# A change to a kernel

A Trainium2 kernel in raw Bass for eight cores. Each change is traced through the code before it is run; then its result is given, and at the end why.

## The inputs

From the reference program:

~~~python
kernel_name = 'mk_hybrid_d1_jaxref_1024_1efda0'
~~~

The reference program's inputs, by name, type and shape, before any split over the cores:

~~~text
L0_attn_a_z: float32 [8, 2048, 1024]
L0_attn_a_wq: float32 [1024, 64]
L0_attn_a_wk: float32 [1024, 64]
L0_attn_a_wv: float32 [1024, 64]
L0_attn_a_fcq_w: float32 [64, 1024]
L0_attn_a_fcq_b: float32 [1024]
L0_attn_a_fck_w: float32 [64, 1024]
L0_attn_a_fck_b: float32 [1024]
L0_attn_a_fcv_w: float32 [64, 1024]
L0_attn_a_fcv_b: float32 [1024]
L0_attn_a_fco_w: float32 [1024, 1024]
L0_attn_a_fco_b: float32 [1024]
L0_attn_b_w_qkv: float32 [1024, 3072]
L0_attn_b_w_proj: float32 [1024, 1024]
L0_attn_b_b_proj: float32 [1024]
L0_ffn_w1: float32 [1024, 4096]
L0_ffn_b1: float32 [4096]
L0_ffn_w2: float32 [4096, 1024]
L0_ffn_b2: float32 [1024]
~~~

## The kernel

This version passes the check below. Parts that the changes do not touch are left out, as marked.

~~~python
import numpy as np
from contextlib import ExitStack
import concourse.bass as bass
import concourse.mybir as mybir
F32 = mybir.dt.float32
BF16 = mybir.dt.bfloat16
AF = mybir.ActivationFunctionType
ALU = mybir.AluOpType
AX = mybir.AxisListType
T = 2048
D = 1024
QW = 512
NT = 4
KC = 16
NPAIR = 8
EPS = 1e-5
NSLOT = 6
def prologue():
    for c in range(8):
        yield "prep", 1, 0, c
    yield "stat", 1, 0
    for t in range(NT):
# ... lines 23 to 32 left out
def ka_units(c):
    for t in range(NT):
        yield "ka", c, t
        if t:
            yield "kan", c, t - 1
    yield "kan", c, NT - 1
    yield "qa", 0, c
    yield "qan", 0, c
def lagged(units, norms, lag):
    for i, un in enumerate(units):
        yield un
        if i >= lag:
            yield norms[i - lag]
    yield from norms[max(0, len(units) - lag):]
def kb_units(t):
    yield from lagged([("kb", t, c) for c in range(8)],
                      [("kbn", t, c) for c in range(8)], 3)
def qb_units(t, lo=0):
    yield from lagged([("qb", t, c) for c in range(lo, 8)],
                      [("qbn", t, c) for c in range(8)], 3 - lo)
def down_units(u, lo, hi):
    for i in range(lo, hi):
        yield "down", u, i // 4, i % 4
        if u < NT and i % 4 == 3:
            yield "prep", 3, u, i // 4
def spread(slots, lo, hi, units):
    units = list(units)
    n = len(units)
    for i, un in enumerate(units):
        slots[lo + i * (hi - lo) // n].append(un)
def next_q(slots, u):
    if u < 3:
        for c in range(7):
            slots[8 * c + 10].append(("qa", u + 1, c))
            slots[8 * c + 12].append(("qan", u + 1, c))
    if u and u <= 3:
        slots[2].insert(0, ("qa", u, 7))
        slots[3].insert(0, ("qan", u, 7))
def fill_first():
    s = [[] for _ in range(64)]
    for c in range(1, 8):
        spread(s, 8 * c - 8, 8 * c - 2, ka_units(c))
    spread(s, 1, 60, (("fvo", c, h) for c in range(8) for h in range(2)))
    s[61].append(("abias",))
    next_q(s, 0)
    return s
# ... lines 79 to 122 left out
        yield "vb", 3, i
    yield from qb_units(3)
    yield "bstart",
def fill_b(v):
    u = v - 1
    s = [[] for _ in range(64)]
    if u < 4:
        return s
    carry = list(down_units(u - 1, 22, 32)) if u > 4 else []
    spread(s, 0, 2, carry[:2])
    spread(s, 2, 10, (("proj", u, e) for e in range(8)))
    for e in range(8):
        s[2 + e + 1].append(("prep", 2, u, e))
    s[11].append(("stat", 2, u))
    spread(s, 13, 17, (("apply", 2, u, c) for c in range(8)))
    spread(s, 10, 19, carry[2:])
    s[20].extend(("up", u, i) for i in range(32))
    spread(s, 21, 64, down_units(u, 0, 22))
    return s
def tail():
    u = 7
    yield "rcp", 63, 0
    yield "rcp", 63, 1
    yield "nrm", 63
    yield from down_units(6, 22, 26)
    for e in range(8):
        yield "proj", u, e
        yield "prep", 2, u, e
    yield from down_units(6, 26, 28)
    yield "stat", 2, u
    yield from down_units(6, 28, 32)
    for c in range(8):
        yield "apply", 2, u, c
    for i in range(32):
        yield "up", u, i
    yield from down_units(u, 0, 32)
def order_of_work():
    yield from prologue()
    for u in range(8):
        slots = fill_first() if u == 0 else fill_a(u) if u < 4 else fill_b(u)
        for g in range(64):
            yield "att", u, g // 8, g % 8
            p = 8 * u + g // 8 - 1
            if p >= 0 and p != 31 and g % 8 < 2:
                yield "rcp", p, g % 8
            if p >= 0 and p != 31 and g % 8 == 2:
                yield "nrm", p
            yield from slots[g]
        if u == 3:
            yield "rcp", 31, 0
            yield "rcp", 31, 1
            yield "nrm", 31
            yield from between()
    yield from tail()
NORMS = ("kan", "qan", "kbn", "qbn")
def build():
    nc = bass.Bass("TRN2", target_bir_lowering=False)
    xT = nc.dram_tensor("xT", [D, T], F32, kind="ExternalInput").ap()
    wqk_d = nc.dram_tensor("wqk", [128, 1024], F32, kind="ExternalInput").ap()
    wv_d = nc.dram_tensor("wv", [128, 512], F32, kind="ExternalInput").ap()
    fcqk_d = nc.dram_tensor("fcqk", [128, 1024], F32, kind="ExternalInput").ap()
    fcvt_d = nc.dram_tensor("fcvt", [128, 512], F32, kind="ExternalInput").ap()
    fco_d = nc.dram_tensor("fco", [4, 128, 2048], F32, kind="ExternalInput").ap()
    wproj_d = nc.dram_tensor("wproj", [4, 128, 2048], F32, kind="ExternalInput").ap()
    wqkv_d = nc.dram_tensor("wqkv", [12, 128, 2048], F32, kind="ExternalInput").ap()
    w1_d = nc.dram_tensor("w1", [16, 128, 2048], F32, kind="ExternalInput").ap()
    w2_d = nc.dram_tensor("w2", [16, 128, 2048], F32, kind="ExternalInput").ap()
    bias_d = nc.dram_tensor("biascols", [128, 80], F32, kind="ExternalInput").ap()
    yT = nc.dram_tensor("yT", [D, T], F32, kind="ExternalOutput").ap()
    wqkv_b = nc.dram_tensor("wqkv_b", [12, 128, 2048], BF16, kind="Internal").ap()
    w1_b = nc.dram_tensor("w1_b", [16, 128, 2048], BF16, kind="Internal").ap()
    w2_b = nc.dram_tensor("w2_b", [16, 128, 2048], BF16, kind="Internal").ap()
    ka_h = nc.dram_tensor("ka_h", [8, 128, T], BF16, kind="Internal").ap()
    kb_h = nc.dram_tensor("kb_h", [8, 128, T], BF16, kind="Internal").ap()
    vb_h = nc.dram_tensor("vb_h", [8, 128, T], BF16, kind="Internal").ap()
    qb_h = nc.dram_tensor("qb_h", [4, 8, 128, QW], BF16, kind="Internal").ap()
    xs_h = nc.dram_tensor("xs_h", [4, 128, 4096], F32, kind="Internal").ap()
    work = list(order_of_work())
    with ExitStack() as ctx:
        def sbt(nm, shp, dt):
            return ctx.enter_context(nc.sbuf_tensor(nm, shp, dt))
        def pst(nm, shp, dt):
            return ctx.enter_context(nc.psum_tensor(nm, shp, dt))
        def sem(nm):
            return ctx.enter_context(nc.semaphore(nm))
        XR = sbt("XR", [128, 2 * 4096], F32)
        HF = sbt("HID", [128, 8192], F32)
        WR = sbt("WR", [128, NSLOT * 2048], BF16)
        PRJ = sbt("PRJ", [128, 8192], BF16)
        XN = sbt("XN", [128, 4096], BF16)
        XN3 = sbt("XN3", [128, 4096], BF16)
        XSQ = sbt("XSQ", [128, 4096], BF16)
        OT = sbt("OT", [128, 2 * 4096], BF16)
        PB = sbt("PB", [128, 4 * 1024], BF16)
        QT = sbt("QT", [128, 4096], BF16)
        ST = sbt("ST", [128, 4096], BF16)
        KB = sbt("KB", [128, 3 * 2048], BF16)
        VR = sbt("VR", [128, 2 * 2048], BF16)
        MEAN = sbt("MEAN", [128, 512], F32)
        RSTD = sbt("RSTD", [128, 512], F32)
        TMP = sbt("TMP", [128, 1024], F32)
        ZC = sbt("ZC", [128, 512], F32)
        OC = sbt("OC", [128, 512], F32)
        NSQ = sbt("NSQ", [128, 3072], BF16)
        bcols = sbt("bcols", [128, 80], F32)
        ones = sbt("ones", [128, 128], BF16)
        epsb = sbt("epsb", [128, 1], F32)
        BV = sbt("BV", [128, 16], BF16)
        BVF = sbt("BVF", [128, 8], F32)
        ABIAS = sbt("ABIAS", [128, 8], F32)
        KM = sbt("KM", [128, 32], F32)
        KX = sbt("KX", [128, 8], F32)
        KMB = sbt("KMB", [128, 32], F32)
        KXB = sbt("KXB", [128, 8], F32)
        QXA = sbt("QXA", [128, 32], F32)
        QX = sbt("QX", [128, 32], F32)
        EB = sbt("EB", [128, 16], F32)
        EBB = sbt("EBB", [128, 32], F32)
        S0 = pst("S0", [128, 1024], F32)
        S1 = pst("S1", [128, 1024], F32)
        SB = (S0, S1)
        PO = pst("PO", [128, 512], F32)
        PZ = pst("PZ", [128, 512], F32)
        F0 = pst("F0", [128, 512], F32)
        F1 = pst("F1", [128, 512], F32)
        FB = (F0, F1)
        QK64 = VR[:, 0:2048]
        VL = VR[:, 2048:3072]
        FCQK = VR[:, 3072:4096]
        WQK = XN3[:, 0:1024]
        WV = XN3[:, 1024:1536]
        FCV = XN3[:, 2048:3072]
        HID = HF[:, :].bitcast(BF16)
        def b_col(base, c):
            return bcols[:, base + c:base + c + 1]
        def xtile(u):
            if u in (-2, -1):
                return HF[:, (u + 2) * 4096:(u + 2) * 4096 + 4096]
            return XR[:, (u % 2) * 4096:(u % 2) * 4096 + 4096]
        def xch(ln, c):
            k, u = ln
            v = u - 4 if k == 1 and u >= 2 else u
            return xtile(v)[:, c * 512:c * 512 + 512]
        def xnch(ln, c):
            k, u = ln
            if k == 1:
                base = XN if u % 2 == 0 else OT
            else:
                base = XN if k == 2 or u == 3 else XN3
            return base[:, c * 512:c * 512 + 512]
        def chunk(buf, c, n=512):
            return buf[:, c * n:c * n + n]
        def kbuf(p):
            return KB[:, (p % 3) * 2048:(p % 3) * 2048 + 2048]
        def vbuf(p):
            return VR[:, (p % 2) * 2048:(p % 2) * 2048 + 2048]
        def otile(u, c):
            return OT[:, (u % 2) * 4096 + c * 512:(u % 2) * 4096 + c * 512 + 512]
        bank_of, turn_of = {}, {}
        turns = [0, 0]
        open_bank, last_bank = None, 1
        def take(key, b):
            bank_of[key], turn_of[key] = b, turns[b]
            turns[b] += 1
        for un in work:
            kind = un[0]
            if kind in ("att", "prep", "apply", "bstart", "rcp", "nrm"):
# ... lines 290 to 311 left out
        for un in work:
# ... lines 313 to 322 left out
        for un in work:
# ... lines 324 to 339 left out
        def block(name):
            o = (block_no[name] % NSLOT) * 2048
            return WR[:, o:o + 2048]
        s_const = sem("const_set")
# ... lines 344 to 355 left out
        s_full = [sem("bank%d_full" % i) for i in range(2)]
        s_free = [sem("bank%d_read" % i) for i in range(2)]
        s_s = sem("scores_done")
        s_e = sem("exp_done")
        s_pv = sem("pv_done")
        s_oz = sem("oz_copied")
# ... lines 362 to 375 left out
        s_vl = [sem("v_loaded%d" % i) for i in range(2)]
        s_ql = [sem("q_loaded%d" % c) for c in range(8)]
        s_st = [sem("st_spilled%d" % c) for c in range(8)]
        def nslot(kind, i):
            return 2 + i % 4 if kind[1] == "b" else i % 2
        def nturn(kind, i):
            return i // (4 if kind[1] == "b" else 2) + 1
        def full(key):
            return s_full[bank_of[key]], turn_of[key] + 1
        def freed(key):
            return s_free[bank_of[key]], turn_of[key] + 1
        def bank(key):
            return FB[bank_of[key]]
        def k_loads(p):
            return p // 3 + 1 - (3, 3, 2)[p % 3]
        def v_loads(p):
            return (p - 32) // 2 + 1
        def pe_take(pe, key):
            if turn_of[key]:
                pe.wait_ge(s_free[bank_of[key]], turn_of[key])
            return FB[bank_of[key]]
        def pe_block(pe, name):
            if name[0] == "fco":
                pe.wait_ge(s_fco, 16 * 4)
            else:
                n = block_no[name]
                pe.wait_ge(s_w[n % NSLOT],
                           16 * (n // NSLOT) + (0 if n % NSLOT < 4 else 16))
            return block(name)
        def pe_scores(pe, s):
            p, kc = s // 16, s % 16
            u, c = p // 8, p % 8
            if kc == 0:
                if u == 0:
                    pe.wait_ge(*freed(("ka", c, 3)))
                else:
                    pe.wait_ge(s_kl[p % 3], 16 * k_loads(p))
                if u < 4:
                    pe.wait_ge(*freed(("qa", u, c)))
                else:
                    pe.wait_ge(s_ql[c], 16 * (u - 3))
            if s >= 2:
                pe.wait_ge(s_e, s - 1)
            ps = SB[s % 2]
            kt = kbuf(p)[:, kc * 128:kc * 128 + 128]
            qt = chunk(QT, c)
            pe.matmul(ps[:, 0:512], kt[0:64, :], qt[0:64, :], start=True, stop=True,
                      tile_position=(0, 0))
            pe.matmul(ps[:, 512:1024], kt[64:128, :], qt[64:128, :], start=True,
                      stop=True, tile_position=(64, 0)).then_inc(s_s, 1)
        def pe_values(pe, s):
            p, kc = s // 16, s % 16
            first, last = kc == 0, kc == KC - 1
            pe.wait_ge(s_e, s + 1)
            if first and p:
                pe.wait_ge(s_oz, 2 * p)
            if first and p >= 32:
                pe.wait_ge(s_vl[p % 2], 16 * v_loads(p))
            pb = PB[:, (s % 4) * 1024:(s % 4) * 1024 + 1024]
            if p < 32:
                v0 = v1 = VL[:, kc * 64:kc * 64 + 64]
            else:
                v0 = vbuf(p)[:, kc * 128:kc * 128 + 64]
                v1 = vbuf(p)[:, kc * 128 + 64:kc * 128 + 128]
            pe.matmul(PO[0:64, :], v0, pb[:, 0:512], start=first, stop=last,
                      tile_position=(0, 0))
            pe.matmul(PO[64:128, :], v1, pb[:, 512:1024], start=first, stop=last,
                      tile_position=(0, 64))
            pe.matmul(PZ[0:64, :], ones[:, 0:64], pb[:, 0:512], start=first, stop=last,
                      tile_position=(0, 0))
            pe.matmul(PZ[64:128, :], ones[:, 0:64], pb[:, 512:1024], start=first,
                      stop=last, tile_position=(0, 64)).then_inc(s_pv, 1)
        def pe_program(pe):
            pe.wait_ge(s_const, 3)
            for un in work:
                kind = un[0]
                if kind == "att":
                    s = 2 * (64 * un[1] + 8 * un[2] + un[3])
                    if s in (0, 512):
                        pe_scores(pe, s)
                        pe_scores(pe, s + 1)
                    if s + 2 not in (512, 1024):
                        pe_scores(pe, s + 2)
                        pe_scores(pe, s + 3)
                    pe_values(pe, s)
                    pe_values(pe, s + 1)
                elif kind == "stat":
                    ln = un[1:]
                    n = ln_no[ln]
                    ps = pe_take(pe, un + (0,))
                    for c in range(8):
                        pe.wait_ge(s_xb, 8 * n + c + 1)
                        t = pe.matmul(ps[:, :], ones[:, :], xnch(ln, c), start=(c == 0),
                                      stop=(c == 7))
                    t.then_inc(s_full[bank_of[un + (0,)]], 1)
                    ps = pe_take(pe, un + (1,))
                    pe.wait_ge(s_sq, 8 * n + 8)
                    for c in range(8):
                        t = pe.matmul(ps[:, :], ones[:, :], chunk(XSQ, c),
                                      start=(c == 0), stop=(c == 7))
                    t.then_inc(s_full[bank_of[un + (1,)]], 1)
                elif kind == "zqk":
                    t0 = un[1]
# ... lines 479 to 481 left out
                    for c in range(8):
                        pe.wait_ge(s_ap, 16 * ln_no[1, t0] + 2 * c + 2)
                        t = pe.matmul(ps[:, :], chunk(WQK, c, 128), xnch((1, t0), c),
                                      start=(c == 0), stop=(c == 7))
                    t.then_inc(s_full[bank_of[un]], 1)
                elif kind == "zv":
                    ps = pe_take(pe, un)
                    for j in range(4):
                        for c in range(8):
                            t = pe.matmul(ps[:, j * 64:j * 64 + 64],
                                          xnch((1, un[1]), c)[:, j * 128:j * 128 + 128],
                                          chunk(WV, c, 64), start=(c == 0),
                                          stop=(c == 7))
                    t.then_inc(s_full[bank_of[un]], 1)
                elif kind == "ka":
                    c, t0 = un[1:]
                    ps = pe_take(pe, un)
                    pe.wait_ge(*freed(("zqk", t0)))
                    pe.matmul(ps[:, :], chunk(FCQK, c, 128)[64:128, :],
                              chunk(QK64, t0)[64:128, :], start=True, stop=True,
                              tile_position=(64, 0)).then_inc(s_full[bank_of[un]], 1)
                elif kind == "qa":
                    u, c = un[1:]
                    ps = pe_take(pe, un)
                    pe.wait_ge(*freed(("zqk", u)))
                    pe.matmul(ps[:, :], chunk(FCQK, c, 128)[0:64, :],
                              chunk(QK64, u)[0:64, :], start=True, stop=True,
                              tile_position=(0, 0)).then_inc(s_full[bank_of[un]], 1)
                elif kind in NORMS:
                    i = norm_no[un]
                    ps = pe_take(pe, un)
                    pe.wait_ge(s_nsq[nslot(un[0], i)], nturn(un[0], i))
                    pe.matmul(ps[:, :], ones[:, :], chunk(NSQ, nslot(un[0], i)), start=True,
                              stop=True).then_inc(s_full[bank_of[un]], 1)
                elif kind == "fvo":
                    c, h = un[1:]
                    w = pe_block(pe, ("fco", c // 2))
                    ps = pe_take(pe, un)
                    o = (c % 2) * 1024 + h * 512
                    pe.matmul(ps[:, :], chunk(FCV, c, 128), w[:, o:o + 512], start=True,
                              stop=True).then_inc(s_full[bank_of[un]], 1)
                elif kind == "abias":
                    ps = pe_take(pe, un)
                    pe.wait_ge(s_bv, 4)
                    for e in range(8):
                        for c in range(8):
                            o = (c % 2) * 1024 + e * 128
                            t = pe.matmul(ps[:, 2 * e:2 * e + 2],
                                          block(("fco", c // 2))[:, o:o + 128],
                                          BV[:, 2 * c:2 * c + 2], start=(c == 0),
                                          stop=(c == 7))
                    t.then_inc(s_full[bank_of[un]], 1)
                elif kind == "proj":
                    u, e = un[1:]
                    ps = pe_take(pe, un)
                    if e == 0:
                        pe.wait_ge(s_ot, 8 * u + 8)
                        if u == 0:
                            pe.wait_ge(*freed(("fvo", 7, 0)))
                            pe.wait_ge(*freed(("fvo", 7, 1)))
                        if u == 4:
                            pe.wait_ge(s_prj, 64)
                    for c in range(8):
                        o = c * 1024 + e * 128
                        t = pe.matmul(ps[:, :], PRJ[:, o:o + 128], otile(u, c),
                                      start=(c == 0), stop=(c == 7))
                    t.then_inc(s_full[bank_of[un]], 1)
                elif kind in ("kb", "qb"):
                    t0, c = un[1:]
                    w = pe_block(pe, (kind, t0, c // 2))
                    ps = pe_take(pe, un)
                    for dc in range(8):
# ... lines 554 to 556 left out
                        t = pe.matmul(ps[:, :], w[:, o:o + 128], xnch((3, t0), dc),
                                      start=(dc == 0), stop=(dc == 7))
                    t.then_inc(s_full[bank_of[un]], 1)
                elif kind == "vb":
                    t0, h, j = un[1], un[2] // 4, un[2] % 4
                    w = (pe_block(pe, ("vb", t0, h, 0)), pe_block(pe, ("vb", t0, h, 1)))
                    ps = pe_take(pe, un)
                    for dc in range(8):
                        o = (dc % 4) * 512
                        t = pe.matmul(ps[:, :],
                                      xnch((3, t0), dc)[:, j * 128:j * 128 + 128],
                                      w[dc // 4][:, o:o + 512], start=(dc == 0),
                                      stop=(dc == 7))
                    t.then_inc(s_full[bank_of[un]], 1)
                elif kind == "up":
                    u, uc = un[1:]
                    w = pe_block(pe, ("up", u, uc // 2))
                    ps = pe_take(pe, un)
                    for dc in range(8):
# ... lines 576 to 578 left out
                        t = pe.matmul(ps[:, :], w[:, o:o + 128], chunk(XN, dc),
                                      start=(dc == 0), stop=(dc == 7))
                    t.then_inc(s_full[bank_of[un]], 1)
                elif kind == "down":
                    u, e, q = un[1:]
                    if q == 0:
                        pe_take(pe, un[:3])
                        if e == 0:
                            pe.wait_ge(*freed(("up", u, 30)))
                            pe.wait_ge(*freed(("up", u, 31)))
                    ps = bank(un[:3])
                    if q % 2 == 0:
# ... lines 591 to 597 left out
                    if q == 3:
                        t.then_inc(s_full[bank_of[un[:3]]], 1)
        def act_exp(act, s):
            u, c = s // 128, s // 16 % 8
            if s % 16 == 0 and u < 4:
                act.wait_ge(s_eb, eb_no[u, c] + 1)
            if s == 512:
                act.wait_ge(s_ebb, 4)
            if s >= 4:
                act.wait_ge(s_pv, s - 3)
            act.wait_ge(s_s, s + 1)
            col = (u % 2) * 8 + c if u < 4 else (u - 4) * 8 + c
            act.activation(PB[:, (s % 4) * 1024:(s % 4) * 1024 + 1024], SB[s % 2][:, :],
                           AF.Exp, bias=(EB if u < 4 else EBB)[:, col:col + 1],
                           scale=0.125).then_inc(s_e, 1)
        def act_program(act):
            for t in range(NT):
                act.dma_start(xtile(t if t < 2 else t - 4)[:, 2048:4096].rearrange(
                    "p (c n) -> p c n", c=4), xT[512:1024, t * QW:t * QW + QW].rearrange(
                        "(c p) n -> p c n", p=128)).then_inc(s_x[t], 16)
            act.wait_ge(s_const, 3)
            for un in work:
                kind = un[0]
                if kind == "att":
                    s = 2 * (64 * un[1] + 8 * un[2] + un[3])
                    if s in (0, 512):
                        act_exp(act, s)
                        act_exp(act, s + 1)
                    if s + 2 not in (512, 1024):
                        act_exp(act, s + 2)
                        act_exp(act, s + 3)
                    if un[1] == 0 and un[3] == 2:
                        c = un[2]
                        act.wait_ge(*freed(("ka", c, 3)))
                        act.dma_start(ka_h[c], kbuf(c)).then_inc(s_ka[c], 16)
                elif kind == "prep":
# ... lines 634 to 638 left out
                    else:
                        act.wait_ge(*freed(("proj" if ln[0] == 2 else "down", ln[1], c)))
                    if c == 0 and n:
                        prev = [k for k, v in ln_no.items() if v == n - 1][0]
                        act.wait_ge(*full(("stat",) + prev + (1,)))
                    act.activation(chunk(XSQ, c), xch(ln, c),
                                   AF.Square).then_inc(s_sq, 1)
                elif kind == "stat":
                    n = ln_no[un[1:]]
                    act.wait_ge(*freed(un + (1,)))
                    act.activation(RSTD[:, :], RSTD[:, :], AF.Ln,
                                   bias=epsb[:, 0:1]).then_inc(s_lx, 1)
# ... lines 651 to 653 left out
                elif kind == "zqk":
                    act.wait_ge(*full(un))
                    act.activation(chunk(QK64, un[1]), bank(un)[:, :],
                                   AF.Identity).then_inc(s_free[bank_of[un]], 1)
                elif kind == "zv":
                    act.wait_ge(*full(un))
                    act.activation(chunk(VL, un[1], 256), bank(un)[:, 0:256],
                                   AF.Identity).then_inc(s_free[bank_of[un]], 1)
                elif kind in ("kb", "qb"):
                    t0, c = un[1:]
                    i = norm_no[kind + "n", t0, c]
                    act.wait_ge(*freed(un))
                    if i >= 4:
                        act.wait_ge(*full(norm_list["b"][i - 4]))
                    act.activation(chunk(NSQ, nslot(un[0], i)), chunk(ST, c),
                                   AF.Square).then_inc(
                        s_nsq[nslot(un[0], i)], 1)
                elif kind == "vb":
                    t0, i = un[1:]
                    act.wait_ge(*full(un))
                    act.wait_ge(s_st[i], 16 * (3 * t0 + 1))
                    act.activation(chunk(ST, i), bank(un)[:, :],
                                   AF.Identity).then_inc(s_free[bank_of[un]], 1)
                elif kind == "up":
                    u, uc = un[1:]
                    act.wait_ge(*full(un))
                    if uc == 0 and u:
                        act.wait_ge(*full(("down", u - 1, 7)))
                    act.activation(chunk(HID, uc), bank(un)[:, :], AF.Gelu,
                                   bias=b_col(48, uc)).then_inc(s_free[bank_of[un]], 1)
        def dve_resid(dve, key, u, e, bias):
            dve.wait_ge(*full(key))
            x = xtile(u)[:, e * 512:e * 512 + 512]
            dve.scalar_tensor_tensor(x, bank(key)[:, :], bias, x, ALU.add,
                                     ALU.add).then_inc(s_free[bank_of[key]], 1)
        def dve_program(dve):
            dve.memset(ones[:, :], 1.0).then_inc(s_const, 1)
            dve.memset(epsb[:, :], EPS).then_inc(s_const, 1)
            dve.memset(FCV[:, :], 0.0).then_inc(s_const, 1)
            dve.wait_ge(s_bias, 16)
            bv = BV[:, :].rearrange("p (c j) -> p c j", j=2)
            dve.tensor_copy(bv[:, :, 0:1], bcols[:, 16:24].rearrange(
                "p (c j) -> p c j", j=1)).then_inc(s_bv, 1)
            dve.wait_ge(s_bv, 1)
            dve.tensor_copy(BVF[:, :].rearrange("p (c j) -> p c j", j=1),
                            bv[:, :, 0:1]).then_inc(s_bv, 1)
            dve.wait_ge(s_bv, 2)
            dve.tensor_sub(BVF[:, :], bcols[:, 16:24], BVF[:, :]).then_inc(s_bv, 1)
            dve.wait_ge(s_bv, 3)
            dve.tensor_copy(bv[:, :, 1:2], BVF[:, :].rearrange(
                "p (c j) -> p c j", j=1)).then_inc(s_bv, 1)
            for un in work:
                kind = un[0]
                if kind == "att":
                    u, c, d = un[1:]
                    p = 8 * u + c
                    if d < 7:
                        continue
                    dve.wait_ge(s_pv, 16 * p + 16)
                    if p:
                        dve.wait_ge(s_ot, p)
                    dve.tensor_copy(OC[:, :], PO[:, :]).then_inc(s_oz, 1)
                    dve.tensor_copy(ZC[:, :], PZ[:, :]).then_inc(s_oz, 1)
                elif kind == "rcp":
                    p, h = un[1:]
                    z = ZC[:, 256 * h:256 * h + 256]
                    dve.wait_ge(s_oz, 2 * p + 2)
                    dve.reciprocal(z, z).then_inc(s_rc, 1)
                elif kind == "nrm":
                    p = un[1]
                    u, c = p // 8, p % 8
                    dve.wait_ge(s_rc, 2 * p + 2)
                    if c == 0 and u >= 2:
                        dve.wait_ge(*full(("proj", u - 2, 7)))
                    if p == 0:
                        dve.wait_ge(*full(("zv", 3)))
                    dve.tensor_mul(otile(u, c), OC[:, :], ZC[:, :]).then_inc(s_ot, 1)
                elif kind == "prep":
                    ln, c = un[1:3], un[3]
                    if ln[0] == 1:
                        if c == 0:
                            dve.wait_ge(s_x[ln[1]], 32)
                            if ln[1] >= 2:
                                dve.wait_ge(*full(("zv", ln[1] - 2)))
                    else:
                        dve.wait_ge(*freed(("proj" if ln[0] == 2 else "down", ln[1], c)))
                        if c == 0 and (ln[0] == 2 and ln[1] or ln == (3, 3)):
                            v = ln[1] - 1 if ln[0] == 2 else 3
                            dve.wait_ge(*full(("up", v, 31)))
                        if c == 0 and ln == (2, 4):
                            dve.wait_ge(*full(("qb", 3, 7)))
                        if c == 0 and ln == (2, 0):
                            dve.wait_ge(*full(("zv", 2)))
                        if c == 0 and ln == (3, 0):
                            dve.wait_ge(*full(("zv", 3)))
                        if c == 0 and ln[0] == 3 and ln[1] in (1, 2):
                            dve.wait_ge(*full(("qb", ln[1] - 1, 7)))
                    dve.tensor_copy(xnch(ln, c), xch(ln, c)).then_inc(s_xb, 1)
                elif kind == "stat":
# ... lines 753 to 755 left out
                    k0, k1 = un + (0,), un + (1,)
                    dve.wait_ge(*full(k0))
                    dve.tensor_scalar_mul(MEAN[:, :], bank(k0)[:, :], 1.0 / D).then_inc(
                        s_free[bank_of[k0]], 1)
                    dve.wait_ge(*freed(k0))
                    dve.tensor_mul(RSTD[:, :], MEAN[:, :], MEAN[:, :]).then_inc(s_mv, 1)
                    dve.wait_ge(s_mv, n + 1)
                    dve.wait_ge(*full(k1))
                    dve.scalar_tensor_tensor(RSTD[:, :], bank(k1)[:, :], 1.0 / D,
                                             RSTD[:, :], ALU.mult,
# ... lines 766 to 778 left out
                elif kind == "ka":
                    c, t0 = un[1:]
                    dve.wait_ge(*full(un))
                    if c >= 3 and t0 == 0:
                        dve.wait_ge(s_s, 16 * (c - 3) + 16)
                        dve.wait_ge(s_ka[c - 3], 16)
                    kt = chunk(kbuf(c), t0)
                    dve.tensor_scalar_add(kt, bank(un)[:, :], b_col(8, c)).then_inc(
                        s_free[bank_of[un]], 1)
                    dve.wait_ge(*freed(un))
                    i = norm_no["kan", c, t0]
                    if i >= 2:
                        dve.wait_ge(*full(norm_list[un[0][1]][i - 2]))
                    dve.tensor_mul(chunk(NSQ, nslot(un[0], i)), kt, kt).then_inc(
                        s_nsq[nslot(un[0], i)], 1)
                elif kind == "qa":
                    u, c = un[1:]
                    dve.wait_ge(*full(un))
                    if u:
                        dve.wait_ge(s_s, 16 * (8 * (u - 1) + c) + 16)
                    qt = chunk(QT, c)
                    dve.tensor_scalar_add(qt, bank(un)[:, :], b_col(0, c)).then_inc(
                        s_free[bank_of[un]], 1)
                    dve.wait_ge(*freed(un))
                    i = norm_no["qan", u, c]
                    if i >= 2:
                        dve.wait_ge(*full(norm_list[un[0][1]][i - 2]))
                    dve.tensor_mul(chunk(NSQ, nslot(un[0], i)), qt, qt).then_inc(
                        s_nsq[nslot(un[0], i)], 1)
# ... lines 808 to 837 left out
                elif kind == "abias":
                    dve.wait_ge(*full(un))
                    dve.tensor_reduce(ABIAS[:, :], bank(un)[:, 0:16].rearrange(
                        "p (e j) -> p e j", j=2), AX.X, ALU.add).then_inc(
                            s_free[bank_of[un]], 1)
                    dve.wait_ge(*freed(un))
                    dve.tensor_add(ABIAS[:, :], ABIAS[:, :],
                                   bcols[:, 24:32]).then_inc(s_bv, 1)
# ... lines 846 to 862 left out
                elif kind in ("kb", "qb"):
                    t0, c = un[1:]
                    dve.wait_ge(*full(un))
                    n = 3 * t0 + (2 if kind == "qb" else 0)
                    if n:
                        dve.wait_ge(s_st[c], 16 * n)
                        if kind == "kb":
                            i = norm_no["qbn", t0 - 1, c]
                            dve.wait_ge(s_nsq[nslot(un[0], i)], nturn(un[0], i))
                    dve.tensor_copy(chunk(ST, c), bank(un)[:, :]).then_inc(
                        s_free[bank_of[un]], 1)
                elif kind == "bstart":
                    dve.wait_ge(*freed(("qbn", 3, 6)))
                    dve.wait_ge(*freed(("qbn", 3, 7)))
                    dve.reduce_max(KXB[:, :], KMB[:, :].rearrange(
                        "p (c t) -> p c t", t=4), axis=AX.X).then_inc(s_kx, 1)
# ... lines 879 to 887 left out
        def sp_program(sp):
# ... lines 889 to 894 left out
            for n, name in enumerate(blocks):
# ... lines 896 to 911 left out
                if n >= NSLOT:
                    sp.wait_ge(*full(last_user[n - NSLOT]))
                sp.dma_start(block(name), src).then_inc(s_w[n % NSLOT], 16)
            sp.wait_ge(s_y[0], 16 * 16)
            sp.wait_ge(s_y[1], 16 * 16)
        def gp_program(gp):
            gp.dma_start(WQK, wqk_d).then_inc(s_w0, 16)
            gp.dma_start(WV, wv_d).then_inc(s_w0, 16)
            gp.dma_start(FCQK, fcqk_d).then_inc(s_w0, 16)
            gp.wait_ge(s_const, 3)
            fcv = FCV[:, :].rearrange("p (c h j) -> p c h j", h=2, j=64)
            src = fcvt_d.rearrange("p (c j) -> p c j", j=64)
            for h in range(2):
                r = slice(64 * h, 64 * h + 64)
                gp.dma_start(fcv[r, :, h, :], src[r]).then_inc(s_w0, 16)
            for t in range(NT):
                gp.wait_ge(s_x[t], 32)
            for i in range(4):
                gp.dma_start(WR[:, i * 2048:i * 2048 + 2048],
# ... lines 931 to 939 left out
                gp.dma_start(wqkv_b[r], wqkv_d[r]).then_inc(s_cq, 16)
            for un in work:
                kind = un[0]
                if kind == "att":
                    u, c, d = un[1:]
                    p = 8 * u + c
                    if d == 0 and (8 <= p + 2 < 32 or p + 2 >= 34) and p + 2 < 64:
                        gp_load_k(gp, p + 2)
                    if d == 1 and p >= 32 and p + 1 < 64:
                        gp.wait_ge(s_pv, 16 * p)
                        gp_load_v(gp, p + 1)
                    if d == 1 and 24 <= p - 1 < 56 and p != 32:
                        gp_load_q(gp, p - 1)
                elif kind == "kb":
                    t0, c = un[1:]
                    gp.wait_ge(*freed(un))
                    gp.dma_start(kb_h[c][:, t0 * 512:t0 * 512 + 512],
                                 chunk(ST, c)).then_inc(s_st[c], 16)
                elif kind == "qb":
                    t0, c = un[1:]
                    gp.wait_ge(*freed(un))
                    gp.dma_start(qb_h[t0, c], chunk(ST, c)).then_inc(s_st[c], 16)
                elif kind == "vb":
                    t0, h, j = un[1], un[2] // 4, un[2] % 4
                    gp.wait_ge(*freed(un))
                    kc = 4 * t0 + j
                    gp.dma_start(vb_h[4 * h:4 * h + 4, :, kc * 128:kc * 128 + 128]
# ... lines 967 to 981 left out
                elif kind == "proj" and un[1:] == (3, 7):
                    gp.wait_ge(*full(un))
                    for i in range(4):
                        gp.dma_start(PRJ[:, i * 2048:i * 2048 + 2048],
                                     wproj_d[i]).then_inc(s_prj, 16)
                elif kind == "bstart":
                    for c in range(8):
                        gp.wait_ge(s_st[c], 16 * 12)
                    gp_load_k(gp, 32)
                    gp.wait_ge(s_pv, 512)
                    gp_load_v(gp, 32)
                    gp_load_q(gp, 31)
                    gp_load_k(gp, 33)
                elif kind == "down" and un[1] >= 4 and un[3] == 3:
                    u, e = un[1:3]
                    gp.wait_ge(*freed(un[:3]))
                    gp.dma_start(yT[e * 128:e * 128 + 128, (u - 4) * QW:(u - 3) * QW],
                                 xtile(u)[:, e * 512:e * 512 + 512]
                                 ).then_inc(s_y[u % 2], 16)
# ... lines 1001 to 1003 left out
        def gp_load_k(gp, p):
            gp.wait_ge(s_s, 16 * (p - 3) + 16)
            if p < 32:
                gp.wait_ge(s_ka[p % 8], 16)
            if p - 3 < 8:
                gp.wait_ge(s_ka[p - 3], 16)
            gp.dma_start(kbuf(p), (ka_h if p < 32 else kb_h)[p % 8]).then_inc(
                s_kl[p % 3], 16)
        def gp_load_v(gp, p):
            gp.dma_start(vbuf(p), vb_h[p % 8]).then_inc(s_vl[p % 2], 16)
        def gp_load_q(gp, p):
            gp.wait_ge(s_s, 16 * p + 16)
            t0 = p // 8 + 1 - 4
            gp.wait_ge(s_st[p % 8], 16 * (3 * t0 + 3))
            gp.dma_start(chunk(QT, p % 8), qb_h[t0, p % 8]).then_inc(s_ql[p % 8], 16)
# ... lines 1019 to 1024 left out
def _pack_col_tiles(a):
    w = a.shape[1]
    return np.ascontiguousarray(
        a.reshape(8, 128, w).transpose(1, 0, 2).reshape(128, 8 * w))
# ... lines 1029 to 1046 left out
    def pair_rows(w):
        return np.ascontiguousarray(
            w.reshape(4, 2, 128, 1024).transpose(0, 2, 1, 3).reshape(4, 128, 2048))
# ... lines 1050 to 1076 left out
def kernel(**inputs):
    in_maps = host_prep(inputs)
    nc = build()
    res = run_bass_kernel_spmd(nc, in_maps, core_ids=list(range(8)))
    out = np.stack([np.asarray(res.results[c]["yT"]).T for c in range(8)])
    return np.ascontiguousarray(out.astype(np.float32))
~~~

## The check

Each version is built for the chip and then run in the instruction-level simulator with its race detector on. The run must end, and the outputs must be finite and agree with the reference within bounds. A version can fail by a data race, a semaphore race, a deadlock, NaN or inf, wrong values, a read of memory that it has not written, or a refusal by the build. The simulator fills memory that was never written with NaN and refuses most reads of bytes that still belong to an earlier tile.

## Change 1, to the kernel above

~~~diff
--- before.py
+++ after.py
@@ -141,6 +141,7 @@
     return s
 def tail():
     u = 7
+    yield "zb", 63
     yield "rcp", 63, 0
     yield "rcp", 63, 1
     yield "nrm", 63
@@ -163,12 +164,16 @@
         for g in range(64):
             yield "att", u, g // 8, g % 8
             p = 8 * u + g // 8 - 1
-            if p >= 0 and p != 31 and g % 8 < 2:
-                yield "rcp", p, g % 8
-            if p >= 0 and p != 31 and g % 8 == 2:
-                yield "nrm", p
+            if p >= 0 and p != 31:
+                if g % 8 == 1:
+                    yield "zb", p
+                elif g % 8 in (2, 3):
+                    yield "rcp", p, g % 8 - 2
+                elif g % 8 == 4:
+                    yield "nrm", p
             yield from slots[g]
         if u == 3:
+            yield "zb", 31
             yield "rcp", 31, 0
             yield "rcp", 31, 1
             yield "nrm", 31
@@ -212,7 +217,7 @@
         XN = sbt("XN", [128, 4096], BF16)
         XN3 = sbt("XN3", [128, 4096], BF16)
         XSQ = sbt("XSQ", [128, 4096], BF16)
-        OT = sbt("OT", [128, 2 * 4096], BF16)
+        OT = sbt("OT", [128, 4096], BF16)
         PB = sbt("PB", [128, 4 * 1024], BF16)
         QT = sbt("QT", [128, 4096], BF16)
         ST = sbt("ST", [128, 4096], BF16)
@@ -222,6 +227,9 @@
         RSTD = sbt("RSTD", [128, 512], F32)
         TMP = sbt("TMP", [128, 1024], F32)
         ZC = sbt("ZC", [128, 512], F32)
+        ZH = sbt("ZH", [128, 512], BF16)
+        ZL = sbt("ZL", [128, 512], BF16)
+        SEL = sbt("SEL", [128, 128], BF16)
         OC = sbt("OC", [128, 512], F32)
         NSQ = sbt("NSQ", [128, 3072], BF16)
         bcols = sbt("bcols", [128, 80], F32)
@@ -277,7 +285,7 @@
         def vbuf(p):
             return VR[:, (p % 2) * 2048:(p % 2) * 2048 + 2048]
         def otile(u, c):
-            return OT[:, (u % 2) * 4096 + c * 512:(u % 2) * 4096 + c * 512 + 512]
+            return OT[:, c * 512:c * 512 + 512]
         bank_of, turn_of = {}, {}
         turns = [0, 0]
         open_bank, last_bank = None, 1
@@ -425,28 +433,32 @@
                       stop=True, tile_position=(64, 0)).then_inc(s_s, 1)
         def pe_values(pe, s):
             p, kc = s // 16, s % 16
-            first, last = kc == 0, kc == KC - 1
-            pe.wait_ge(s_e, s + 1)
-            if first and p:
-                pe.wait_ge(s_oz, 2 * p)
-            if first and p >= 32:
-                pe.wait_ge(s_vl[p % 2], 16 * v_loads(p))
-            pb = PB[:, (s % 4) * 1024:(s % 4) * 1024 + 1024]
-            if p < 32:
-                v0 = v1 = VL[:, kc * 64:kc * 64 + 64]
-            else:
-                v0 = vbuf(p)[:, kc * 128:kc * 128 + 64]
-                v1 = vbuf(p)[:, kc * 128 + 64:kc * 128 + 128]
-            pe.matmul(PO[0:64, :], v0, pb[:, 0:512], start=first, stop=last,
-                      tile_position=(0, 0))
-            pe.matmul(PO[64:128, :], v1, pb[:, 512:1024], start=first, stop=last,
-                      tile_position=(0, 64))
-            pe.matmul(PZ[0:64, :], ones[:, 0:64], pb[:, 0:512], start=first, stop=last,
-                      tile_position=(0, 0))
-            pe.matmul(PZ[64:128, :], ones[:, 0:64], pb[:, 512:1024], start=first,
-                      stop=last, tile_position=(0, 64)).then_inc(s_pv, 1)
+            for i in range(2):
+                pe.wait_ge(s_e, s + i + 1)
+                if kc == 0 and i == 0:
+                    if p:
+                        pe.wait_ge(s_oz, 3 * p)
+                    if p >= 32:
+                        pe.wait_ge(s_vl[p % 2], 16 * v_loads(p))
+                pb = PB[:, ((s + i) % 4) * 1024:((s + i) % 4) * 1024 + 1024]
+                k = kc + i
+                if p < 32:
+                    v0 = v1 = VL[:, k * 64:k * 64 + 64]
+                else:
+                    v0 = vbuf(p)[:, k * 128:k * 128 + 64]
+                    v1 = vbuf(p)[:, k * 128 + 64:k * 128 + 128]
+                pe.matmul(PO[0:64, :], v0, pb[:, 0:512], start=(k == 0), stop=(k == 15),
+                          tile_position=(0, 0))
+                pe.matmul(PO[64:128, :], v1, pb[:, 512:1024], start=(k == 0),
+                          stop=(k == 15), tile_position=(0, 64))
+            for j in range(4):
+                o = ((s + j // 2) % 4) * 1024 + (j % 2) * 512
+                t = pe.matmul(PZ[32 * j:32 * j + 32, :], ones[:, 0:32],
+                              PB[:, o:o + 512], start=(kc == 0), stop=(kc == 14),
+                              tile_position=(0, 32 * j))
+            t.then_inc(s_pv, 1)
         def pe_program(pe):
-            pe.wait_ge(s_const, 3)
+            pe.wait_ge(s_const, 11)
             for un in work:
                 kind = un[0]
                 if kind == "att":
@@ -458,7 +470,6 @@
                         pe_scores(pe, s + 2)
                         pe_scores(pe, s + 3)
                     pe_values(pe, s)
-                    pe_values(pe, s + 1)
                 elif kind == "stat":
                     ln = un[1:]
                     n = ln_no[ln]
@@ -512,6 +523,13 @@
                     ps = pe_take(pe, un)
                     pe.wait_ge(s_nsq[nslot(un[0], i)], nturn(un[0], i))
                     pe.matmul(ps[:, :], ones[:, :], chunk(NSQ, nslot(un[0], i)), start=True,
+                              stop=True).then_inc(s_full[bank_of[un]], 1)
+                elif kind == "zb":
+                    p = un[1]
+                    ps = pe_take(pe, un)
+                    pe.wait_ge(s_oz, 3 * p + 3)
+                    pe.matmul(ps[:, :], SEL[:, :], ZH[:, :], start=True, stop=False)
+                    pe.matmul(ps[:, :], SEL[:, :], ZL[:, :], start=False,
                               stop=True).then_inc(s_full[bank_of[un]], 1)
                 elif kind == "fvo":
                     c, h = un[1:]
@@ -604,7 +622,7 @@
             if s == 512:
                 act.wait_ge(s_ebb, 4)
             if s >= 4:
-                act.wait_ge(s_pv, s - 3)
+                act.wait_ge(s_pv, (s - 4) // 2 + 1)
             act.wait_ge(s_s, s + 1)
             col = (u % 2) * 8 + c if u < 4 else (u - 4) * 8 + c
             act.activation(PB[:, (s % 4) * 1024:(s % 4) * 1024 + 1024], SB[s % 2][:, :],
@@ -615,7 +633,7 @@
                 act.dma_start(xtile(t if t < 2 else t - 4)[:, 2048:4096].rearrange(
                     "p (c n) -> p c n", c=4), xT[512:1024, t * QW:t * QW + QW].rearrange(
                         "(c p) n -> p c n", p=128)).then_inc(s_x[t], 16)
-            act.wait_ge(s_const, 3)
+            act.wait_ge(s_const, 11)
             for un in work:
                 kind = un[0]
                 if kind == "att":
@@ -690,6 +708,10 @@
             dve.memset(ones[:, :], 1.0).then_inc(s_const, 1)
             dve.memset(epsb[:, :], EPS).then_inc(s_const, 1)
             dve.memset(FCV[:, :], 0.0).then_inc(s_const, 1)
+            for j in range(4):
+                for h in range(2):
+                    dve.memset(SEL[32 * j:32 * j + 32, 64 * h:64 * h + 64],
+                               1.0 / 32.0 if j % 2 == h else 0.0).then_inc(s_const, 1)
             dve.wait_ge(s_bias, 16)
             bv = BV[:, :].rearrange("p (c j) -> p c j", j=2)
             dve.tensor_copy(bv[:, :, 0:1], bcols[:, 16:24].rearrange(
@@ -709,22 +731,29 @@
                     p = 8 * u + c
                     if d < 7:
                         continue
-                    dve.wait_ge(s_pv, 16 * p + 16)
+                    dve.wait_ge(s_pv, 8 * p + 8)
                     if p:
                         dve.wait_ge(s_ot, p)
+                        dve.wait_ge(*full(("zb", p - 1)))
                     dve.tensor_copy(OC[:, :], PO[:, :]).then_inc(s_oz, 1)
-                    dve.tensor_copy(ZC[:, :], PZ[:, :]).then_inc(s_oz, 1)
+                    dve.tensor_copy(ZH[:, :], PZ[:, :]).then_inc(s_oz, 1)
+                    dve.wait_ge(s_oz, 3 * p + 2)
+                    dve.tensor_sub(ZL[:, :], PZ[:, :], ZH[:, :]).then_inc(s_oz, 1)
+                elif kind == "zb":
+                    dve.wait_ge(*full(un))
+                    dve.tensor_copy(ZC[:, :], bank(un)[:, :]).then_inc(
+                        s_free[bank_of[un]], 1)
                 elif kind == "rcp":
                     p, h = un[1:]
                     z = ZC[:, 256 * h:256 * h + 256]
-                    dve.wait_ge(s_oz, 2 * p + 2)
+                    dve.wait_ge(*freed(("zb", p)))
                     dve.reciprocal(z, z).then_inc(s_rc, 1)
                 elif kind == "nrm":
                     p = un[1]
                     u, c = p // 8, p % 8
                     dve.wait_ge(s_rc, 2 * p + 2)
-                    if c == 0 and u >= 2:
-                        dve.wait_ge(*full(("proj", u - 2, 7)))
+                    if c == 0 and u:
+                        dve.wait_ge(*full(("proj", u - 1, 7)))
                     if p == 0:
                         dve.wait_ge(*full(("zv", 3)))
                     dve.tensor_mul(otile(u, c), OC[:, :], ZC[:, :]).then_inc(s_ot, 1)
@@ -918,7 +947,7 @@
             gp.dma_start(WQK, wqk_d).then_inc(s_w0, 16)
             gp.dma_start(WV, wv_d).then_inc(s_w0, 16)
             gp.dma_start(FCQK, fcqk_d).then_inc(s_w0, 16)
-            gp.wait_ge(s_const, 3)
+            gp.wait_ge(s_const, 11)
             fcv = FCV[:, :].rearrange("p (c h j) -> p c h j", h=2, j=64)
             src = fcvt_d.rearrange("p (c j) -> p c j", j=64)
             for h in range(2):
@@ -946,7 +975,7 @@
                     if d == 0 and (8 <= p + 2 < 32 or p + 2 >= 34) and p + 2 < 64:
                         gp_load_k(gp, p + 2)
                     if d == 1 and p >= 32 and p + 1 < 64:
-                        gp.wait_ge(s_pv, 16 * p)
+                        gp.wait_ge(s_pv, 8 * p)
                         gp_load_v(gp, p + 1)
                     if d == 1 and 24 <= p - 1 < 56 and p != 32:
                         gp_load_q(gp, p - 1)
@@ -988,7 +1017,7 @@
                     for c in range(8):
                         gp.wait_ge(s_st[c], 16 * 12)
                     gp_load_k(gp, 32)
-                    gp.wait_ge(s_pv, 512)
+                    gp.wait_ge(s_pv, 256)
                     gp_load_v(gp, 32)
                     gp_load_q(gp, 31)
                     gp_load_k(gp, 33)
~~~

### Trace

1. The hunks, in order.
 - `tail()` gains `("zb", 63)` ahead of the two `rcp` units.
 - `order_of_work`: in each eight-slot pair window, `rcp` moves from g % 8 = 0, 1 to 2, 3. `nrm` moves from 2 to 4. A new `zb` sits at 1. The u == 3 exit gains `("zb", 31)`.
 - `OT` shrinks from 8192 to 4096 bf16 columns, and `otile` loses its u-parity offset.
 - New buffers: ZH and ZL `[128, 512]` BF16, SEL `[128, 128]` BF16.
 - `pe_values` handles two steps per call. PZ is written in four 32-partition strips, and `s_pv` rises once per pair of steps.
 - PE gains a `zb` branch: SEL against ZH and ZL into an F bank.
 - `s_const` target 3 becomes 11. Eight memsets of SEL are added.
 - The ACT wait on `s_pv` is rescaled.
 - DVE `att` now makes three `s_oz` increments. `zb` copies the bank to ZC, `rcp` waits on `freed(zb)`, and `nrm` waits on proj u-1 instead of u-2.
 - GP: `s_const` 11, `s_pv` 8p and 256.

2. `s_const`: ones, epsb and FCV give 3, and 4 x 2 SEL memsets give 8, so the total is 11. All waiters ask for 11, the full count. Strips start at partitions 0, 32, 64 and 96, and together cover all of SEL before the first PE read. Closed.

3. `s_pv` scale. A pair p has 16 steps, so 8 calls and 8 increments.
 - DVE asks 8p + 8. For p = 0 that is 8, which is the call with kc = 14.
 - ACT at s = 4 asks 1 and at s = 5 asks 0 + 1 = 1. The call for s = 0, 1 released PB slots 0 and 1. At s = 6 it asks 2.
 - At s = 1022 it asks 1018 // 2 + 1 = 510, the call for s = 1018, 1019.
 - GP: 256 = 8 x 32.
 Could the last matmul's increment leave an earlier matmul's read open? The Trainium skill, on TensorE, states that MATMULs start and complete in program order, so one increment on the last covers them. Closed.

4. PZ strips. j = 0, 1 take the two halves of step s, and j = 2, 3 the two halves of s + 1. Each strip accumulates over 8 calls with start at kc == 0 and stop at kc == 14. Each strip is one quadrant, so each `start` clears only its own bits in the bank. SEL column half h takes 1/32 from strips with j % 2 == h: 32 rows times 2 strips over 32 gives the sum over both steps for that head. The algebra is right, and ZH + ZL keeps precision beyond one bf16.

5. `s_oz`, ZH, ZL. Three increments per pair, so pair p ends at 3p + 3. `dve.wait_ge(s_oz, 3 * p + 2)` orders ZL's read of ZH after its write. PE's next start of PO and PZ waits `s_oz` 3p for pair p. ZH is rewritten only after `full(("zb", p - 1))`. ZC is rewritten in `zb` p, after the `att` wait on `s_ot` p, which the previous `nrm` raised. No unordered pair appears here.

6. OT at half size. `xnch` for LN 1 with odd u uses `OT[:, c*512 : c*512+512]`, at most column 4096, in bounds. `nrm` of p = 0 waits for zv 3. A later u's first `nrm` waits for `full(("proj", u-1, 7))`. In `fill_b` proj u-1 sits in slots 2 to 9 of window u, and `nrm` 8u is at g = 12, so that unit is earlier in the list. Space falls by 8192 bytes and grows by 1024 + 1024 + 256 bytes per partition, so it shrinks.

7. New position of `nrm` against the slots. Does any unit that needs `nrm` of the previous u's last pair come before g = 4? Take v = 5, so `fill_b(5)` has u = 4.
 - `spread(s, 2, 10, (("proj", u, e) for e in range(8)))`: unit i goes to slot 2 + i * 8 // 8, so `("proj", 4, 0)` is in slot 2 and `("proj", 4, 1)` in slot 3.
 - `s[2 + e + 1].append(("prep", 2, u, e))`: `("prep", 2, 4, 0)` is in slot 3.
 - For g = 0..7 in window 5, p = 8 * 5 + 0 - 1 = 39.
 The generated list is then:
 - g = 1: att, `zb 39`
 - g = 2: att, `rcp 39, 0`, `proj 4, 0`
 - g = 3: att, `rcp 39, 1`, `proj 4, 1`, `prep 2, 4, 0`
 - g = 4: att, `nrm 39`
 Before the change `nrm 39` came at g = 2 ahead of `yield from slots[g]`, so it preceded `proj 4, 0`.

8. Following PE. At `proj`, e == 0: `pe.wait_ge(s_ot, 8 * u + 8)` is a wait for 40. `s_ot` rises once per `nrm` (`.then_inc(s_ot, 1)`), for p = 0, 1, 2 and so on; value 40 is `nrm 39`. So PE stops at `proj 4, 0` until DVE runs `nrm 39`.

9. Following DVE, which walks the same list in order. Before `nrm 39` it must pass `prep 2, 4, 0`, whose branch for ln[0] == 2 is `dve.wait_ge(*freed(("proj" ... , ln[1], c)))`, that is `freed(("proj", 4, 0))`. The bank of `proj 4, 0` is freed only by a reader that runs after `full`. DVE's own proj branch is in unprinted lines; `dve_resid` is the printed helper of that shape, waiting `full(key)`. Whoever frees it, `full` comes from PE's matmul after the `s_ot` wait of step 8. Could a count from another turn meet the wait? `freed` asks turn + 1 of that bank, and PE takes turns in order, so no later turn can supply it while PE is stopped.

10. The cycle: PE at `proj 4, 0` needs `nrm 39`; DVE at or before `prep 2, 4, 0` needs `proj 4, 0`; `nrm 39` lies behind it on DVE. Neither wait depends on timing. The same happens in windows 6 and 7. In `tail`, `nrm 63` precedes proj 7, so that place is clear. `between` and `fill_a` are partly left out, so whether windows 1 to 3 meet it sooner cannot be told from the printed lines.

11. Remaining place: bank assignment for `zb` lies in unprinted lines; `zb` is not in the printed excluded tuple. Nothing more follows there.

12. Weighing. The scale changes, the strip sums and the halved OT hold as printed. The moved `nrm` makes PE and DVE wait on each other in window 5 on every schedule, with no edit to the slots of `fill_b`. The forecast is a deadlock, at the latest in the first `fill_b` window with work.

Verdict before the run: it deadlocks (chance of passing: 4 in 100).

### Result

The version deadlocked.

~~~text
DeadlockException: Deadlock detected!
simulate(): machine quiescent with 5 timeline(s) still parked — deadlock:
  Core 0: DVE waits for PE, PE waits for DVE.
  Core 0: DVE is stuck at I-24419 (EventSemaphore, just before kernel.py:705): bank1_full (Sem125) is 284 and must be >= 285. PE I-11717 (Matmult, kernel.py:564) would add 1, but comes 9 instructions after I-11708, where PE is stuck; 108 more instructions would add to it.
  Core 0: PE is stuck at I-11708 (EventSemaphore, just before kernel.py:564): o_written (Sem133) is 39 and must be >= 40. DVE I-24430 (TensorTensor, kernel.py:759) would add 1, but comes 11 instructions after I-24419, where DVE is stuck; 24 more instructions would add to it.
  Core 0: SP is stuck at I-413 (EventSemaphore, just before kernel.py:943): bank0_full (Sem124) is 285 and must be >= 292. PE I-11742 (Matmult, kernel.py:564) would add 1, but comes 34 instructions after I-11708, where PE is stuck; 114 more instructions would add to it.
  Core 0: ACT is stuck at I-20531 (EventSemaphore, just before kernel.py:628): scores_done (Sem128) is 648 and must be >= 649. PE I-11720 (Matmult, kernel.py:432) would add 1, but comes 12 instructions after I-11708, where PE is stuck; 375 more instructions would add to it.
  Core 0: PL is stuck at I-1070 (EventSemaphore, just before kernel.py:1039): scores_done (Sem128) is 648 and must be >= 656. PE I-11720 (Matmult, kernel.py:432) would add 1, but comes 12 instructions after I-11708, where PE is stuck; 375 more instructions would add to it.
~~~

## Trying a fix

Steps 7 to 10 found it: PE I-11708 holds o_written at 39, needing 40 from `nrm 39`, while DVE I-24419 needs bank1_full 285. The repair must put `proj u, 0` after `nrm`; moving the units of `fill_b` keeps the new `zb` places.

~~~diff
--- before.py
+++ after.py
@@ -131,9 +131,9 @@
     carry = list(down_units(u - 1, 22, 32)) if u > 4 else []
     spread(s, 0, 2, carry[:2])
-    spread(s, 2, 10, (("proj", u, e) for e in range(8)))
+    spread(s, 4, 12, (("proj", u, e) for e in range(8)))
     for e in range(8):
-        s[2 + e + 1].append(("prep", 2, u, e))
-    s[11].append(("stat", 2, u))
-    spread(s, 13, 17, (("apply", 2, u, c) for c in range(8)))
+        s[4 + e + 1].append(("prep", 2, u, e))
+    s[13].append(("stat", 2, u))
+    spread(s, 15, 19, (("apply", 2, u, c) for c in range(8)))
     spread(s, 10, 19, carry[2:])
     s[20].extend(("up", u, i) for i in range(32))
~~~

`nrm 8u+7` at g = 4 now precedes `proj u, 0` in slot 4. `proj u, 7` in slot 11 still precedes the next `nrm` at g = 12, which reuses OT; `stat` follows the last `prep`, and `apply` ends before slot 20. The new risk is that the last `proj` shares its slots with the open `down` bank in windows 6 and 7, as `tail` already does. A race hidden by the deadlock remains possible. Chance of passing: 88 in 100.

The patched version passed the check.

The patched version passes, which confirms the new order in `fill_b`; it was not run on a chip. The patch cures the cycle and keeps every line of the change. It moves `proj`, `prep`, `stat` and `apply` two slots later. How a bank is chosen for `proj` beside an open `down` bank is in left-out lines, so on that point only the pass speaks for the patch. Running `zb`, `rcp` and `nrm` earlier in `order_of_work` is another place to mend, and was not tried. Moving `apply` was not tested alone. In the text before the patch, "PE I-11708 holds o_written at 39" is wrong: PE only waits on it, and DVE raises it.

## Why change 1 failed

The rule comes from the code and the message: each engine passes its waits in list order, so two engines lock when each stops at a wait whose increment lies behind the other's stop. PE stopped at `proj 4, 0` for the increment of `nrm 39`, and DVE had to pass a wait for the result of `proj 4, 0` before it reached `nrm 39`. `order_of_work` yields `nrm` before `yield from slots[g]`, and `nrm` at g = 2 protected slot 2 before the change. A chip would hang too: the Trainium skill, on debugging hangs, lists unsatisfiable semaphore waits as a cause (not run).

The trace in hindsight. Steps 7 to 9 decided it, and they hold. Step 9 left DVE's `proj` branch open because it is not printed, and its argument from `prep` did not need it; the message puts DVE's stop at a wait for a full bank, before `prep`. Step 10 left open whether `fill_a` or `between` would fail sooner; PE's stop at `proj 4, 0`, in window 5, settles that PE got through windows 0 to 4 and the exit after u == 3. The failing version did not reach windows 6 and 7; the patched version ran through them and `tail`. Step 11's bank assignment for `zb` stays unprinted, but the patched version passed with it.

To carry over. When a unit is moved later in a list that several engines walk in order, look for units whose waits need its increment and that now come before it. Such a unit is harmless only if the engine that gives the increment can reach it without passing a wait that depends on the stopped unit or on work behind it. Look in each slot table that places such units, including tables the diff leaves alone.
